# A change to a kernel

A Trainium2 kernel in Tile for eight cores. Each change is traced through the code before it is run; then its result is given, and at the end why.

## The inputs

From the reference program:

~~~python
kernel_name = 'mk_adaln_d1_jaxref_r8_c57417'
~~~

The reference program's inputs, by name, type and shape, before any split over the cores:

~~~text
L0_attn_x: bfloat16 [4, 512, 256]
L0_attn_wq_codes: bfloat16 [256, 2048]
L0_attn_wq_scales: bfloat16 [8, 2048]
L0_attn_bq: bfloat16 [2048]
L0_attn_wk_codes: bfloat16 [256, 2048]
L0_attn_wk_scales: bfloat16 [8, 2048]
L0_attn_bk: bfloat16 [2048]
L0_attn_wv_codes: bfloat16 [256, 2048]
L0_attn_wv_scales: bfloat16 [8, 2048]
L0_attn_bv: bfloat16 [2048]
L0_attn_wo_codes: bfloat16 [2048, 256]
L0_attn_wo_scales: bfloat16 [64, 256]
L0_attn_bo: bfloat16 [256]
L0_ffn_W: bfloat16 [256, 256]
L0_ffn_gate_w: bfloat16 [8, 256]
L0_ffn_A: bfloat16 [8, 16, 256]
L0_ffn_B: bfloat16 [8, 256, 16]
L0_c: bfloat16 [4, 256]
L0_wmod: bfloat16 [256, 1536]
~~~

## The kernel

This version passes the check below. Parts that the changes do not touch are left out, as marked.

~~~python
import concourse.bass as bass
import concourse.tile as tile
from concourse import mybir
from concourse.libnrt import (
    PhysicalAddress,
    get_dma_mask_from_physical,
    logical_to_physical_core_id,
)
F32 = mybir.dt.float32
F16 = mybir.dt.float16
BF = mybir.dt.bfloat16
ALU = mybir.AluOpType
ACTF = mybir.ActivationFunctionType
AX = mybir.AxisListType.X
POOL = mybir.EngineType.Pool
SCALE = 1.0 / float(128.0**0.5)
HPB = ("core_a", "core_b")
def input_shard_spec():
    cols = (None, "hbm")
    return {
        "L0_attn_x": (HPB, None, None),
        "L0_attn_wq_codes": cols,
# ... lines 23 to 33 left out
    }
def _peer(arm, rank):
    logical = arm.logical - arm.logical % 8 + rank
    phys = logical_to_physical_core_id(logical, arm.node_id_4, trn_type="TRN2")
    mask = get_dma_mask_from_physical(int(arm) % 128, phys)
    return PhysicalAddress.from_phys(phys, node_id=arm.node_id_4), mask
def _mask(arm, src, dst):
    base = arm.logical - arm.logical % 8
    ids = [logical_to_physical_core_id(base + r, arm.node_id_4, trn_type="TRN2") for r in (src, dst)]
    return get_dma_mask_from_physical(ids[0] % 128, ids[1])
def kernel(tc: tile.TileContext, ins: dict, outs: list) -> None:
# ... lines 45 to 47 left out
    with (
        tc.tile_pool(name="const", bufs=1) as cp,
        tc.tile_pool(name="work", bufs=2) as wp,
        tc.tile_pool(name="ps_s", bufs=3, space=bass.MemoryType.PSUM) as ps_s,
        tc.tile_pool(name="ps_t", bufs=2, space=bass.MemoryType.PSUM) as ps_t,
        tc.tile_pool(name="ps_o", bufs=1, space=bass.MemoryType.PSUM) as ps_o,
        tc.tile_pool(name="ps_ot", bufs=1, space=bass.MemoryType.PSUM) as ps_ot,
        tc.tile_pool(name="ps_y", bufs=1, space=bass.MemoryType.PSUM) as ps_y,
    ):
        ENG = mybir.EngineType
        x_sb = cp.tile([128, 4, 256], BF, name="x_sb")
        cc_ = cp.tile([128, 2], BF, name="cc_")
        c01 = cp.tile([128, 4], F32, name="c01")
        wma = cp.tile([128, 2, 512], BF, name="wma")
        wmb = cp.tile([128, 2, 1024], BF, name="wmb")
# ... lines 63 to 66 left out
        for n in ("k", "q", "v"):
            codes[n] = cp.tile([128, 2, 1024], BF, name=f"codes_{n}")
            scb[n] = cp.tile([128, 1024], BF, name=f"scb_{n}")
            w16[n] = cp.tile([128, 2, 1024], F16, name=f"w16_{n}")
        def load_w(eng, n, f0, f1):
            cs = slice(f0 * 512, f1 * 512)
            eng.dma_start(
                out=codes[n][:, :, cs], in_=g[f"w{n}_codes"].rearrange("(p j) n -> p j n", j=2)[:, :, cs]
            )
            eng.dma_start(
                out=scb[n][:, cs],
                in_=g[f"w{n}_scales"][:, cs].unsqueeze(1).broadcast_to([8, 16, (f1 - f0) * 512]),
            )
        def dequant(eng, n, f):
            cs = slice(f * 512, f * 512 + 512)
            eng.tensor_tensor(
                w16[n][:, :, cs], codes[n][:, :, cs],
                scb[n][:, cs].unsqueeze(1).broadcast_to([128, 2, 512]), op=ALU.mult,
            )
        def mod_cols(wm, first, name, step):
            pm = ps_y.tile([128, 256], F32, name="pm", tag="y")
# ... lines 88 to 98 left out
            t = cp.tile([128, 4], F32, name=name)
            nc.vector.tensor_tensor(t[:], pm[:, 0:4], c01[:], op=ALU.add)
            return t
        def stats(src, name):
            n = src.shape[1]
            st = wp.tile([128, n, 6], F32, name=f"st_{name}")
            mv = wp.tile([128, n, 2], F32, name=f"mv_{name}")
            for t in range(n):
                nc.vector.bn_stats(st[:, t], src[:, t])
            for t in range(n):
                nc.vector.bn_aggr(mv[:, t], st[:, t])
            rs = wp.tile([128, n], F32, name=f"rs_{name}")
            nc.scalar.activation(rs[:], mv[:, :, 1], ACTF.Ln, bias=eps[:], scale=1.0)
            nc.scalar.activation(rs[:], rs[:], ACTF.Exp, scale=-0.5)
            return mv, rs
        ones16 = cp.tile([128, 128], F16, name="ones16")
        eps = cp.tile([128, 1], F32, name="eps")
        zer = cp.tile([128, 512], F16, name="zer")
        ident = cp.tile([128, 128], F16, name="ident")
        identb = cp.tile([128, 128], BF, name="identb")
        en = cp.tile([128, 2], F32, name="en")
        silu = cp.tile([128, 2], F16, name="silu")
        xn = cp.tile([128, 4, 256], F16, name="xn")
        hT = cp.tile([128, 2, 512], F16, name="hT")
        V = cp.tile([128, 4, 8, 129], F16, name="V")
        codes_o = cp.tile([128, 8, 256], BF, name="codes_o")
        sco = cp.tile([128, 8, 256], BF, name="sco")
        x_own = cp.tile([128, 2, 256], BF, name="x_own")
        bo_b = cp.tile([128, 256], BF, name="bo_b")
        rows = cp.tile([24, 128], BF, name="rows")
        fw = cp.tile([128, 2, 256], BF, name="fw")
        fa = cp.tile([128, 256], BF, name="fa")
        fg = cp.tile([8, 256], BF, name="fg")
        fb = cp.tile([128, 2, 8, 16], BF, name="fb")
        cols = cp.tile([128, 24], F32, name="cols")
        bqs = cp.tile([128, 8], F32, name="bqs")
        bvc = cp.tile([128, 8], F16, name="bvc")
        with tc.manual_schedule():
# ... lines 137 to 152 left out
            for b in range(4):
                nc.sync.dma_start(
                    out=sco[b * 32 : b * 32 + 32], in_=scv[b].unsqueeze(0).broadcast_to([32, 8, 256])
                )
            nc.sync.dma_start(out=fw[:], in_=g["ffn_W"].rearrange("(j p) n -> p j n", p=128))
# ... lines 158 to 166 left out
            nc.gpsimd.affine_select(
                out=ident[:], in_=ones16[:], compare_op=ALU.is_equal, fill=0.0, base=0,
                pattern=[[-1, 128]], channel_multiplier=1,
            )
# ... lines 171 to 174 left out
            par_v = nc.vector.snap(nc.vector.partition_id() % 2)
            nc.gpsimd.memset(c01[:, 0:2], 0.0)
            nc.gpsimd.memset(c01[:, 2:4], 1.0)
            wps = ps_o.tile([128, 512], F32, name="wps", tag="o")
            def warm(n, w=512):
                for _ in range(n):
                    nc.tensor.matmul(
                        wps[:, 0:w], lhsT=ones16[:], rhs=zer[:, 0:w], start=True, stop=True
                    )
            warm(9)
            nc.vector.tensor_copy(identb[:], ident[:])
            mvs, rss_ = [], []
            for hf in range(2):
                mv = cp.tile([128, 2, 2], F32, name=f"mv1_{hf}")
                st = cp.tile([128, 2, 6], F32, name=f"st1_{hf}")
                rs = cp.tile([128, 2], F32, name=f"rs1_{hf}")
# ... lines 191 to 194 left out
                if hf == 0:
                    nc.gpsimd.tensor_scalar(en[:], cc_[:], -1.0, 80.0, op0=ALU.mult, op1=ALU.min)
                    nc.scalar.activation(en[:], en[:], ACTF.Exp)
                    nc.gpsimd.tensor_scalar(en[:], en[:], 1.0, None, op0=ALU.add)
                nc.scalar.activation(rs[:], mv[:, :, 1], ACTF.Ln, bias=eps[:], scale=1.0)
                nc.scalar.activation(rs[:], rs[:], ACTF.Exp, scale=-0.5)
                mvs.append(mv)
                rss_.append(rs)
            nb = cp.tile([128, 2], F32, name="nb")
            def norm_v(t):
                mv, rs = mvs[t // 2], rss_[t // 2]
                nc.vector.tensor_scalar(
                    xn[:, t], x_sb[:, t], mv[:, t % 2, 0:1], rs[:, t % 2 : t % 2 + 1],
                    op0=ALU.subtract, op1=ALU.mult,
                )
            def norm_a(t):
                mv, rs = mvs[t // 2], rss_[t // 2]
                b = nb[:, t // 2 : t // 2 + 1]
                nc.vector.scalar_tensor_tensor(
                    b, mv[:, 1, 0:1], -1.0, rs[:, 1:2], op0=ALU.mult, op1=ALU.mult
                )
                nc.scalar.activation(xn[:, t], x_sb[:, t], ACTF.Identity, bias=b, scale=rs[:, 1:2])
# ... lines 217 to 222 left out
            ph = [ps_t.tile([128, 512], F16, name=f"ph{j}", tag="pt") for j in range(2)]
            def tr(t):
                for j in range(2):
                    nc.tensor.transpose(
                        ph[j][:, t * 128 : (t + 1) * 128], xn[:, t, j::2], ident[:]
                    )
            tr(0)
# ... lines 230 to 236 left out
            for hf in range(2):
                dst = slice(hf * 256, hf * 256 + 256)
                off_v, off_a = ((p * 256 if hf else (1 - p) * 256) for p in (par_v, par_a))
                nc.vector.tensor_scalar(
                    hT[:, 0, dst], ph[0][:, bass.ds(off_v, 256)],
                    moda[:, 2:3], moda[:, 0:1], op0=ALU.mult, op1=ALU.add,
                )
                nc.scalar.activation(
                    hT[:, 1, dst], ph[1][:, bass.ds(off_a, 256)], ACTF.Identity,
                    bias=moda[:, 1:2], scale=moda[:, 3:4],
                )
            pr = ps_ot.tile([128, 1024], BF, name="pr", tag="ot")
            nc.tensor.transpose(pr[:, 0:24], rows[:], identb[0:24, 0:24])
            warm(3)
            nc.vector.tensor_copy(cols[:], pr[:, 0:24])
            nc.vector.tensor_scalar(bqs[:], cols[:, 8:16], SCALE, None, op0=ALU.mult)
            dequant(nc.vector, "q", 0)
            dequant(nc.vector, "v", 0)
# ... lines 255 to 258 left out
            nc.gpsimd.dma_start(
                out=x_own[:],
                in_=g["x"][0, bass.ds(par_g * 256, 256), :].rearrange("(t p) d -> p t d", p=128),
            )
            nc.gpsimd.dma_start(out=bo_b[:], in_=g["bo"][None, :].broadcast_to([128, 256]))
            nc.gpsimd.dma_start(out=fg[:], in_=g["ffn_gate_w"][:, :])
            nc.gpsimd.memset(V[:, :, :, 128:129], 1.0)
        mb = cp.tile([128, 4, 2], F32, name="mb")
        modb = mb[:].rearrange("p a b -> p (a b)")[:, 2:6]
        ga16 = cp.tile([128, 256], F16, name="ga16")
        wos = cp.tile([128, 8, 256], F16, name="wos")
        wo16 = cp.tile([128, 8, 256], F16, name="wo16")
        brow = cp.tile([128, 256], F16, name="brow")
        gbo = cp.tile([128, 256], F16, name="gbo")
        fws = cp.tile([128, 2, 256], F16, name="fws")
        fas = cp.tile([128, 256], F16, name="fas")
        fgs = cp.tile([8, 256], F16, name="fgs")
        fbs = cp.tile([128, 2, 128], F16, name="fbs")
        wallc = cp.tile([128, 2, 392], F16, name="wallc")
        sbh = cp.tile([128, 4], F16, name="sbh")
        sbw = cp.tile([128, 392], F32, name="sbw")
        mnw = cp.tile([128, 392], F32, name="mnw")
        wall = cp.tile([128, 2, 520], F16, name="wall")
        def mod_b():
            pm = ps_y.tile([128, 256], F32, name="pmb", tag="y")
            for m in range(8):
                for j in range(2):
                    nc.tensor.matmul(
                        pm[:, m : m + 1], lhsT=wmb[:, j, m * 128 : m * 128 + 128],
                        rhs=silu[:, j : j + 1], start=(j == 0), stop=(j == 1),
                    )
            nc.vector.tensor_copy(mb[:], pm[:, 0:8].rearrange("p (a b) -> p a b", b=2))
            nc.vector.tensor_scalar(mb[:, 2], mb[:, 2], 1.0, None, op0=ALU.add)
            gg = mb[:, 0::3]
            g2 = cp.tile([128, 2, 2], F32, name="g2")
            sg = cp.tile([128, 2, 2], F32, name="sg")
            nc.vector.tensor_scalar(sg[:], gg, 0.0, 0.5, op0=ALU.is_ge, op1=ALU.subtract)
            nc.vector.tensor_scalar(g2[:], gg, 2.0, None, op0=ALU.mult)
            nc.vector.scalar_tensor_tensor(g2[:], g2[:], -1.0, g2[:], op0=ALU.mult, op1=ALU.max)
            nc.vector.scalar_tensor_tensor(gg, g2[:], 0.5, sg[:], op0=ALU.max, op1=ALU.mult)
            dg = cp.tile([128, 2, 128], F16, name="dg")
            for j in range(2):
                nc.vector.tensor_scalar(dg[:, j], ident[:], mb[:, 0, j : j + 1], None, op0=ALU.mult)
            return dg
        def mod_c(dg):
            pg = ps_y.tile([128, 256], F32, name="pg", tag="y")
            nc.tensor.matmul(
                pg[:], lhsT=ones16[:], rhs=dg[:].rearrange("p a b -> p (a b)"), start=True, stop=True
            )
            nc.scalar.activation(ga16[:], pg[:], ACTF.Copy)
        def ffn_prep():
            for j in range(2):
                nc.gpsimd.tensor_scalar(
                    fws[:, j], fw[:, j], mb[:, 3, j : j + 1], 1.0, op0=ALU.mult, op1=ALU.mult
                )
                nc.gpsimd.tensor_scalar(
                    fbs[:, j], fb[:, j].rearrange("p e r -> p (e r)"), mb[:, 3, j : j + 1], 16.0,
                    op0=ALU.mult, op1=ALU.mult,
                )
            nc.gpsimd.tensor_copy(fas[:], fa[:])
            nc.gpsimd.tensor_copy(fgs[:], fg[:])
            nc.gpsimd.tensor_copy(sbh[:], modb)
        def ffn_rows(k):
            p = ps_s.tile([128, 392], F32, name="psb", tag="s")
            for j in range(2):
                c = 2 * k + j
                nc.tensor.matmul(
                    p[:], lhsT=sbh[:, c : c + 1].broadcast_to([128, 128]), rhs=wall[:, j, 0:392],
                    start=(j == 0), stop=(j == 1),
                )
            if k:
                nc.scalar.activation(mnw[:], p[:], ACTF.Copy, scale=1.0 / 256)
            else:
                nc.scalar.activation(sbw[:], p[:], ACTF.Copy)
        def ffn_centre(j):
            t = wp.tile([128, 392], F32, name="wsc")
            nc.gpsimd.tensor_scalar(
                t[:], wall[:, j, 0:392], modb[:, 2 + j : 3 + j], 1.0, op0=ALU.mult, op1=ALU.mult
            )
            nc.gpsimd.tensor_tensor(wallc[:, j], t[:], mnw[:], op=ALU.subtract)
        def wo_first(q):
            sl = slice(2 * q, 2 * q + 2)
            nc.gpsimd.tensor_tensor(wos[:, sl], codes_o[:, sl], sco[:, sl], op=ALU.mult)
        def wo_second(q):
            sl = slice(2 * q, 2 * q + 2)
            nc.gpsimd.tensor_tensor(
                wo16[:, sl], wos[:, sl], ga16[:].unsqueeze(1).broadcast_to([128, 2, 256]),
                op=ALU.mult,
            )
        def bias_row():
            pb = ps_s.tile([128, 512], F32, name="pb", tag="s")
            for h in range(8):
                nc.tensor.matmul(
                    pb[:, 0:256], lhsT=bvc[:, h : h + 1].broadcast_to([128, 128]), rhs=wo16[:, h],
                    start=(h == 0), stop=False,
                )
            nc.tensor.matmul(pb[:, 0:256], lhsT=ident[:], rhs=gbo[:], start=False, stop=True)
            nc.scalar.activation(brow[:], pb[:, 0:256], ACTF.Copy)
        def ffn_weights(j):
            pf = ps_s.tile([128, 520], F16, name="pf", tag="s")
            cs = slice(j * 128, (j + 1) * 128)
            for o_ in range(2):
                nc.tensor.transpose(pf[:, o_ * 128 : (o_ + 1) * 128], fws[:, o_, cs], ident[:])
            nc.tensor.transpose(pf[:, 256:264], fgs[:, cs], ident[0:8, 0:8])
            nc.tensor.transpose(pf[:, 264:392], fas[:, cs], ident[:])
            nc.tensor.transpose(pf[:, 392:520], fbs[:, j], ident[:])
            nc.vector.tensor_copy(wall[:, j], pf[:])
        KT = cp.tile([128, 8, 512], F16, name="KT")
        QT = cp.tile([128, 8, 512], F16, name="QT")
        def proj(n, h):
            if True:
                p = ps_s.tile([128, 512], F32, name="pkq", tag="s")
                for j in range(2):
                    nc.tensor.matmul(
                        p[:], lhsT=w16[n][:, j, h * 128 : (h + 1) * 128], rhs=hT[:, j],
                        start=(j == 0), stop=(j == 1),
                    )
                if n == "k":
                    nc.scalar.activation(
                        KT[:, h], p[:], ACTF.Identity, bias=cols[:, h : h + 1], scale=1.0
                    )
                elif h < 4:
                    nc.vector.tensor_scalar(
                        QT[:, h], p[:], SCALE, bqs[:, h : h + 1], op0=ALU.mult, op1=ALU.add
                    )
                else:
                    nc.scalar.activation(
                        QT[:, h], p[:], ACTF.Identity, bias=bqs[:, h : h + 1], scale=SCALE
                    )
        def proj_v(f, t):
            p = ps_t.tile([128, 512], F32, name="pv", tag="pt")
            for j in range(2):
                nc.tensor.matmul(
                    p[:], lhsT=hT[:, j, t * 128 : (t + 1) * 128],
                    rhs=w16["v"][:, j, f * 512 : (f + 1) * 512], start=(j == 0), stop=(j == 1),
                )
            dst = V[:, t, f * 4 : f * 4 + 4, 0:128]
            src = p[:].rearrange("p (h d) -> p h d", d=128)
            if (f, t) in ((0, 1), (1, 1), (1, 2), (1, 3)):
                nc.scalar.activation(dst, src, ACTF.Copy)
            else:
                nc.vector.tensor_copy(dst, src)
        U = {}
        units = [(qt, hp) for qt in (0, 2, 1, 3) for hp in range(4)]
        nu = len(units)
        def st_a(u, heads=(0, 1)):
            qt, hp = u
            d = U.setdefault(u, {})
            if heads[0] == 0:
                d["pexp"] = wp.tile([128, 2, 512], F16, name="pexp", bufs=3)
                d["nm"] = wp.tile([128, 2], F32, name="nm", bufs=4)
            nm = d["nm"]
            for i in heads:
                h = hp * 2 + i
                s = ps_s.tile([128, 512], F32, name="s", tag="s")
                nc.tensor.matmul(
                    s[:], lhsT=QT[:, h, qt * 128 : (qt + 1) * 128], rhs=KT[:, h], start=True, stop=True
                )
                nc.vector.tensor_reduce(nm[:, i : i + 1], s[:], AX, ALU.max, negate=True)
                nc.scalar.activation(
                    d["pexp"][:, i], s[:], ACTF.Exp, bias=nm[:, i : i + 1], scale=1.0
                )
        def st_b(u):
            d = U[u]
            pt = ps_t.tile([128, 2, 512], F16, name="pt", tag="pt")
            for i in range(2):
                for j in range(4):
                    nc.tensor.transpose(
                        pt[:, i, j * 128 : (j + 1) * 128], d["pexp"][:, i, j * 128 : (j + 1) * 128], ident[:]
                    )
            d["ptsb"] = wp.tile([128, 2, 512], F16, name="ptsb", bufs=3)
            nc.vector.tensor_copy(d["ptsb"][:], pt[:])
        def st_c(u):
            qt, hp = u
            d = U[u]
            pool, tag = (ps_s, "s") if u == units[-2] else (ps_o, "o")
            o = d["o"] = pool.tile([128, 2, 129], F32, name="o", tag=tag)
            for i in range(2):
                h = hp * 2 + i
                for j in range(4):
                    nc.tensor.matmul(
                        o[:, i], lhsT=d["ptsb"][:, i, j * 128 : (j + 1) * 128], rhs=V[:, j, h],
                        start=(j == 0), stop=(j == 3),
                    )
            rc = d["rc"] = wp.tile([128, 2, 1], F32, name="rc", bufs=4)
            nc.vector.reciprocal(rc[:], o[:, :, 128:129])
            d["on"] = wp.tile([128, 2, 128], F16, name="on", bufs=3)
            if u in (units[0], units[-3]):
                nc.vector.tensor_tensor(
                    d["on"][:], o[:, :, 0:128], rc[:].broadcast_to([128, 2, 128]), op=ALU.mult
                )
        def st_n(u):
            d = U[u]
            if u != units[0]:
                for i in range(2):
                    nc.scalar.activation(
                        d["on"][:, i], d["o"][:, i, 0:128], ACTF.Copy, scale=d["rc"][:, i]
                    )
        L = {}
        def last_b(i):
            d = U[units[-1]]
            pt = ps_t.tile([128, 512], F16, name="ptl", tag="pt")
            for j in range(4):
                nc.tensor.transpose(
                    pt[:, j * 128 : (j + 1) * 128], d["pexp"][:, i, j * 128 : (j + 1) * 128], ident[:]
                )
            t = L["p", i] = wp.tile([128, 512], F16, name=f"ptl{i}")
            nc.vector.tensor_copy(t[:], pt[:])
        def last_c():
            d = U[units[-1]]
            o = ps_s.tile([128, 2, 129], F32, name="ol", tag="s")
            for i in range(2):
                for j in range(4):
                    nc.tensor.matmul(
                        o[:, i], lhsT=L["p", i][:, j * 128 : (j + 1) * 128], rhs=V[:, j, 6 + i],
                        start=(j == 0), stop=(j == 3),
                    )
            rc = wp.tile([128, 2, 1], F32, name="rcl")
            nc.vector.reciprocal(rc[:], o[:, :, 128:129])
            d["on"] = wp.tile([128, 2, 128], F16, name="on", bufs=3)
            nc.vector.tensor_tensor(
                d["on"][:], o[:, :, 0:128], rc[:].broadcast_to([128, 2, 128]), op=ALU.mult
            )
        def st_t(u):
            d = U[u]
            pool, tag = (ps_t, "pt") if u == units[-1] else (ps_ot, "ot")
            ot = d["ot"] = pool.tile([128, 2, 128], F16, name="ot", tag=tag)
            for i in range(2):
                nc.tensor.transpose(ot[:, i], d["on"][:, i], ident[:])
        def st_e(u):
            d = U[u]
            d["osb"] = wp.tile([128, 2, 128], F16, name="osb", bufs=3)
            if u == units[-1]:
                nc.vector.tensor_copy(d["osb"][:], d["ot"][:])
            else:
                nc.scalar.activation(d["osb"][:], d["ot"][:], ACTF.Copy)
        Y = {}
        xob = cp.tile([128, 2, 256], F16, name="xob")
        def st_y(u):
            qt, hp = u
            d = U.pop(u)
            if hp == 0 and qt < 3:
                Y[qt] = ps_y.tile([128, 256], F32, name="y", tag="y")
            if hp == 0 and qt == 3:
                Y[3] = [
                    ps_y.tile([128, 128], F32, name="y3a", tag="y"),
                    ps_s.tile([128, 128], F32, name="y3b", tag="s"),
                ]
            def mm(lhsT, rhs, start, stop):
                if qt < 3:
                    nc.tensor.matmul(Y[qt][:], lhsT=lhsT, rhs=rhs, start=start, stop=stop)
                else:
                    for c in range(2):
                        nc.tensor.matmul(
                            Y[3][c][:], lhsT=lhsT, rhs=rhs[:, c * 128 : (c + 1) * 128],
                            start=start, stop=stop,
                        )
            for i in range(2):
                osb = d["osb"][:, i]
                mm(osb, wo16[:, hp * 2 + i], hp == 0 and i == 0, qt == 3 and hp == 3 and i == 1)
            if qt < 2 and hp == 3:
                mm(ident[:], brow[:], False, True)
            if qt == 2 and hp == 3:
                mm(ident[:], xob[:, 0], False, False)
                mm(ident[:], recv[:, 0], False, True)
            if qt == 3 and hp == 1:
                mm(ident[:], xob[:, 1], False, False)
            if qt == 3 and hp == 2:
                mm(ident[:], recv[:, 1], False, False)
        ysend = cp.tile([128, 2, 256], F16, name="ysend")
        recv = cp.tile([128, 2, 256], F16, name="recv")
        F = {0: {}, 1: {}}
        def f_stats(t):
            d = F[t]
            mv = d["mv"] = wp.tile([128, 2], F32, name="mv2")
            if t == 0:
                st = wp.tile([128, 6], F32, name="st2")
                nc.vector.bn_stats(st[:], d["x2"][:])
            else:
                st = wp.tile([128, 2, 6], F32, name="st3")
                x2h = d["x2h"] = wp.tile([128, 256], F16, name="x2h")
                nc.vector.bn_stats(st[:, 1], Y[3][1][:])
                nc.scalar.activation(x2h[:, 0:128], Y[3][0][:], ACTF.Copy)
                nc.vector.bn_stats(st[:, 0], Y[3][0][:])
                nc.scalar.activation(x2h[:, 128:256], Y[3][1][:], ACTF.Copy)
            nc.vector.bn_aggr(mv[:], st[:])
        def f_rstd(t):
            d = F[t]
            rs = d["rs"] = wp.tile([128, 1], F32, name="rs2")
            nc.scalar.activation(rs[:], d["mv"][:, 1:2], ACTF.Ln, bias=eps[:], scale=1.0)
            nc.scalar.activation(rs[:], rs[:], ACTF.Exp, scale=-0.5)
        def f_copy(t):
            d = F[t]
            x2 = d["x2"] = wp.tile([128, 256], F32, name="x2")
            if t == 0:
                nc.scalar.activation(x2[:], Y[2][:], ACTF.Copy)
            else:
                for c in range(2):
                    nc.scalar.activation(x2[:, c * 128 : (c + 1) * 128], Y[3][c][:], ACTF.Copy)
        def f_half(t):
            d = F[t]
            d["x2h"] = wp.tile([128, 256], F16, name="x2h")
            nc.gpsimd.tensor_copy(d["x2h"][:], d["x2"][:])
        def f_x2s(t):
            d = F[t]
            d["x2s"] = wp.tile([128, 256], F32, name="x2s")
            nc.gpsimd.tensor_tensor(d["x2s"][:], d["x2"][:], sbw[:, 0:256], op=ALU.add)
        def f_mm0(t):
            d = F[t]
            f = ps_s.tile([128, 392], F32, name="f0", tag="s")
            for j in range(2):
                nc.tensor.matmul(f[:], lhsT=d["xT"][:, j], rhs=wallc[:, j], start=(j == 0), stop=(j == 1))
            fs = wp.tile([128, 392], F32, name="fs")
            nc.scalar.activation(fs[:], f[:], ACTF.Copy, scale=d["rs"][:])
            nc.gpsimd.tensor_tensor(fs[:, 256:392], fs[:, 256:392], sbw[:, 256:392], op=ALU.add)
            d["lg"], d["hA"] = fs[:, 256:264], fs[:, 264:392]
            pre = wp.tile([128, 256], F32, name="pre")
            nc.gpsimd.tensor_tensor(pre[:], fs[:, 0:256], d["x2s"][:], op=ALU.add)
            d["pre"] = pre
        def f_tr(t):
            d = F[t]
            p2 = d["p2"] = ps_t.tile([128, 2, 128], F16, name="p2", tag="pt")
            for j in range(2):
                nc.tensor.transpose(p2[:, j], d["x2h"][:, j * 128 : (j + 1) * 128], ident[:])
        def f_xT(t):
            d = F[t]
            d["xT"] = wp.tile([128, 2, 128], F16, name="xT")
            if t == 0:
                nc.scalar.activation(d["xT"][:], d["p2"][:], ACTF.Copy)
            else:
                nc.vector.tensor_copy(d["xT"][:], d["p2"][:])
        def f_mm(t):
            d = F[t]
            xT = d["xT"]
            f = d["f"] = ps_s.tile([128, 512], F32, name="f", tag="s")
            f1 = ps_s.tile([128, 256], F32, name="f1", tag="s")
# ... lines 595 to 603 left out
        def f_lg(t):
            d = F[t]
            if t == 1:
                lg = wp.tile([128, 8], F32, name="lg")
                nc.vector.scalar_tensor_tensor(
                    lg[:], d["f"][:, 0:8], d["rs"][:], sbw[:, 256:264], op0=ALU.mult, op1=ALU.add
                )
                d["lg"] = lg[:]
            lg = d["lg"]
            nm1 = wp.tile([128, 1], F32, name="nm1")
            nc.vector.tensor_reduce(nm1[:], lg, AX, ALU.max, negate=True)
            ex = d["ex"] = wp.tile([128, 8], F32, name="ex")
            nc.scalar.activation(ex[:], lg, ACTF.Exp, bias=nm1[:], scale=1.0)
            m8 = d["m8"] = wp.tile([128, 8], F32, name="m8")
            nc.vector.max(m8[:], lg)
        def f_hA(t):
            d = F[t]
            hA = wp.tile([128, 128], F16, name="hA")
            d["hA"] = hA[:]
            nc.vector.scalar_tensor_tensor(
                hA[:], d["f"][:, 8:136], d["rs"][:], sbw[:, 264:392], op0=ALU.mult, op1=ALU.add
            )
        def f_pre(t):
            d = F[t]
            p0 = wp.tile([128, 256], F32, name="p0")
            nc.scalar.activation(p0[:], d["f1"], ACTF.Copy, scale=d["rs"][:])
            pre = d["pre"] = wp.tile([128, 256], F32, name="pre")
            nc.gpsimd.tensor_tensor(pre[:], p0[:], d["x2s"][:], op=ALU.add)
        def f_hw(t):
            d = F[t]
            em = wp.tile([128, 8], F32, name="em")
            ss = d["ss"] = wp.tile([128, 1], F32, name="ss")
            nc.vector.scalar_tensor_tensor(
                em[:], d["lg"], d["m8"][:, 1:2], d["ex"][:], op0=ALU.is_ge, op1=ALU.mult,
                accum_out=ss[:],
            )
            hw = wp.tile([128, 8, 16], F16, name="hw")
            nc.vector.tensor_tensor(
                hw[:], d["hA"].rearrange("p (e r) -> p e r", r=16),
                em[:].unsqueeze(2).broadcast_to([128, 8, 16]), op=ALU.mult,
            )
            d["hw"] = hw
        def f_p3(t):
            d = F[t]
            p3 = d["p3"] = ps_t.tile([128, 128], F16, name="p3", tag="pt")
            nc.tensor.transpose(p3[:], d["hw"][:].rearrange("p e r -> p (e r)"), ident[:])
        def f_hwT(t):
            d = F[t]
            rss = d["rss"] = wp.tile([128, 1], F32, name="rss")
            hwT = d["hwT"] = wp.tile([128, 128], F16, name="hwT")
            if t == 0:
                nc.scalar.activation(hwT[:], d["p3"][:], ACTF.Copy)
            else:
                nc.vector.tensor_copy(hwT[:], d["p3"][:])
            nc.vector.reciprocal(rss[:], d["ss"][:])
        def f_phw(t):
            d = F[t]
            ph_ = d["ph"] = ps_s.tile([128, 512], F32, name="phw", tag="s")
            nc.tensor.matmul(ph_[:, 0:256], lhsT=d["hwT"][:], rhs=wall[:, :, 392:520], start=True, stop=True)
        def f_x3(t):
            d = F[t]
            x3 = d["x3"] = cp.tile([128, 256], BF, name=f"x3_{t}")
            nc.vector.scalar_tensor_tensor(
                x3[:], d["ph"][:, 0:256], d["rss"][:], d["pre"][:], op0=ALU.mult, op1=ALU.add
            )
        def warm_tail():
            w = ps_o.tile([128, 512], F32, name="wt", tag="o")
            for _ in range(18):
                nc.tensor.matmul(w[:, 0:128], lhsT=ones16[:], rhs=zer[:, 0:128], start=True, stop=True)
        gath = cp.tile([128, 2, 8, 256], BF, name="gath")
        with tc.collective(
            replica_groups=[list(range(8))], shared_outs=[recv[:], gath[:]], sems=4
        ) as cc:
            def gather(t):
                sem = cc.sems[2 + t]
                x3 = F[t]["x3"]
                for arm in tc.SwitchCoreId([POOL]):
                    rank = arm.logical % 8
                    if rank == 0:
                        nc.gpsimd.tensor_copy(gath[:, t, 0], x3[:])
                        total = sum(bin(_mask(arm, r, 0)).count("1") for r in range(1, 8))
                        cc.wait_inc(sem, total, acquire=[gath[:, t]])
                    else:
                        pa, mask = _peer(arm, 0)
                        cc.remote_dma(
                            gath[:, t, rank], x3[:], remote_sem=sem, pid=pa.pnc,
                            routing_id=pa.rid, dma_engine_mask=mask,
                        )
            def send_half(t):
                for arm in tc.SwitchCoreId([POOL]):
                    pa, mask = _peer(arm, (arm.logical % 8) ^ 1)
                    cc.remote_dma(
                        recv[:, t], ysend[:, t], remote_sem=cc.sems[t], pid=pa.pnc,
                        routing_id=pa.rid, dma_engine_mask=mask,
                    )
                    if arm.logical % 8 and t == 0:
                        nc.gpsimd.memset(gath[:], 0.0)
                    cc.wait_inc(cc.sems[t], bin(mask).count("1"), acquire=[recv[:, t]])
            def on(k, f):
                if 0 <= k < nu:
                    f(units[k])
            def after_y(k):
                if 0 <= k < nu and units[k][1] == 3:
                    qt = units[k][0]
                    if qt < 2:
                        nc.scalar.activation(ysend[:, qt], Y[qt][:], ACTF.Copy)
                        send_half(qt)
            def step(i):
                pr = i < 3
                fs = FS.get(i, ((), (), ()))
                on(i - 3, st_n)
                if i == 0:
                    st_a(units[0], (0,))
                    proj_v(0, 0)
                    st_a(units[0], (1,))
                    proj_v(0, 1)
                else:
                    on(i, st_a)
                for f in fs[0]:
                    f(0)
                on(i - 1, st_b)
                if i == 2:
                    nc.vector.tensor_copy(bvc[:], cols[:, 16:24])
                    M["dg"] = mod_b()
                for f in fs[1]:
                    f(0)
                on(i - 3, st_t)
                if pr:
                    proj("k", 2 * i + 2)
                on(i - 2, st_c)
                if pr:
                    proj("q", 2 * i + 2)
                if 0 < i < 4:
                    proj_v(i // 2, 2 * (i % 2))
                on(i - 3, st_e)
                if pr:
                    proj("k", 2 * i + 3)
                on(i - 4, st_y)
                if pr:
                    proj("q", 2 * i + 3)
                if 0 < i < 4:
                    proj_v(i // 2, 2 * (i % 2) + 1)
                if i == 2:
                    mod_c(M["dg"])
                    for q in range(4):
                        wo_second(q)
                    nc.gpsimd.tensor_scalar(gbo[:], bo_b[:], 0.5, None, op0=ALU.mult)
                    nc.gpsimd.tensor_tensor(gbo[:], gbo[:], ga16[:], op=ALU.mult)
                    ffn_prep()
                if i in (7, 8):
                    ffn_weights(i - 7)
                if i in (9, 10):
                    ffn_rows(10 - i)
                if i == 9:
                    ffn_centre(0)
                    ffn_centre(1)
                if i == 5:
                    bias_row()
                if i == 6:
                    nc.gpsimd.tensor_tensor(xob[:], x_own[:], brow[:].unsqueeze(1).broadcast_to([128, 2, 256]), op=ALU.add)
                after_y(i - 4)
                for f in fs[2]:
                    f(0)
            M = {}
            FS = {
                11: ((), (), (f_copy, f_half)),
                12: ((), (), (f_tr,)),
# ... lines 771 to 773 left out
            with tc.manual_schedule():
# ... lines 775 to 779 left out
                for i in range(nu - 1):
                    step(i)
                n = nu - 1
                on(n - 3, st_n)
                on(n, st_a)
                on(n - 1, st_b)
                on(n - 3, st_t)
                on(n - 2, st_c)
                on(n - 3, st_e)
                last_b(0)
                on(n - 4, st_y)
                after_y(n - 4)
                last_b(1)
                on(n - 2, st_t)
                on(n - 2, st_e)
                on(n - 1, st_c)
                f_lg(0)
                on(n - 1, st_n)
                last_c()
                on(n - 3, st_y)
                f_hw(0)
                on(n - 1, st_t)
                on(n - 1, st_e)
                on(n, st_t)
                on(n, st_e)
                on(n - 2, st_y)
                f_p3(0)
                on(n - 1, st_y)
                f_hwT(0)
                on(n, st_y)
                f_phw(0)
                f_stats(1)
# ... lines 812 to 819 left out
                f_x2s(1)
                f_lg(1)
                f_hA(1)
                f_pre(1)
                f_hw(1)
                f_p3(1)
                f_hwT(1)
                f_phw(1)
                f_x3(1)
# ... lines 829 to 833 left out
~~~

## The check

Each version is built for the chip and then run in the instruction-level simulator with its race detector on. The run must end, and the outputs must be finite and agree with the reference within bounds. A version can fail by a data race, a semaphore race, a deadlock, NaN or inf, wrong values, a read of memory that it has not written, or a refusal by the build. The simulator fills memory that was never written with NaN and refuses most reads of bytes that still belong to an earlier tile. Tile gives a tile its slot at its first write; tiles of one tag take their slots in the order in which the code first writes them, while other ready work may be reordered; a deadlock over slots is found when the kernel is built.

## Change 1, to the kernel above

~~~diff
--- before.py
+++ after.py
@@ -50,8 +50,7 @@
         tc.tile_pool(name="work", bufs=2) as wp,
         tc.tile_pool(name="ps_s", bufs=3, space=bass.MemoryType.PSUM) as ps_s,
         tc.tile_pool(name="ps_t", bufs=2, space=bass.MemoryType.PSUM) as ps_t,
-        tc.tile_pool(name="ps_o", bufs=1, space=bass.MemoryType.PSUM) as ps_o,
-        tc.tile_pool(name="ps_ot", bufs=1, space=bass.MemoryType.PSUM) as ps_ot,
+        tc.tile_pool(name="ps_o", bufs=2, space=bass.MemoryType.PSUM) as ps_o,
         tc.tile_pool(name="ps_y", bufs=1, space=bass.MemoryType.PSUM) as ps_y,
     ):
         ENG = mybir.EngineType
@@ -120,7 +119,7 @@
         silu = cp.tile([128, 2], F16, name="silu")
         xn = cp.tile([128, 4, 256], F16, name="xn")
         hT = cp.tile([128, 2, 512], F16, name="hT")
-        V = cp.tile([128, 4, 8, 129], F16, name="V")
+        V = cp.tile([128, 4, 8, 128], F16, name="V")
         codes_o = cp.tile([128, 8, 256], BF, name="codes_o")
         sco = cp.tile([128, 8, 256], BF, name="sco")
         x_own = cp.tile([128, 2, 256], BF, name="x_own")
@@ -175,7 +174,7 @@
             par_v = nc.vector.snap(nc.vector.partition_id() % 2)
             nc.gpsimd.memset(c01[:, 0:2], 0.0)
             nc.gpsimd.memset(c01[:, 2:4], 1.0)
-            wps = ps_o.tile([128, 512], F32, name="wps", tag="o")
+            wps = ps_s.tile([128, 512], F32, name="wps", tag="s")
             def warm(n, w=512):
                 for _ in range(n):
                     nc.tensor.matmul(
@@ -245,7 +244,7 @@
                     hT[:, 1, dst], ph[1][:, bass.ds(off_a, 256)], ACTF.Identity,
                     bias=moda[:, 1:2], scale=moda[:, 3:4],
                 )
-            pr = ps_ot.tile([128, 1024], BF, name="pr", tag="ot")
+            pr = ps_o.tile([128, 1024], BF, name="pr", tag="o")
             nc.tensor.transpose(pr[:, 0:24], rows[:], identb[0:24, 0:24])
             warm(3)
             nc.vector.tensor_copy(cols[:], pr[:, 0:24])
@@ -262,7 +261,6 @@
             )
             nc.gpsimd.dma_start(out=bo_b[:], in_=g["bo"][None, :].broadcast_to([128, 256]))
             nc.gpsimd.dma_start(out=fg[:], in_=g["ffn_gate_w"][:, :])
-            nc.gpsimd.memset(V[:, :, :, 128:129], 1.0)
         mb = cp.tile([128, 4, 2], F32, name="mb")
         modb = mb[:].rearrange("p a b -> p (a b)")[:, 2:6]
         ga16 = cp.tile([128, 256], F16, name="ga16")
@@ -279,6 +277,7 @@
         sbw = cp.tile([128, 392], F32, name="sbw")
         mnw = cp.tile([128, 392], F32, name="mnw")
         wall = cp.tile([128, 2, 520], F16, name="wall")
+        M = {}
         def mod_b():
             pm = ps_y.tile([128, 256], F32, name="pmb", tag="y")
             for m in range(8):
@@ -330,12 +329,15 @@
                 nc.scalar.activation(mnw[:], p[:], ACTF.Copy, scale=1.0 / 256)
             else:
                 nc.scalar.activation(sbw[:], p[:], ACTF.Copy)
-        def ffn_centre(j):
-            t = wp.tile([128, 392], F32, name="wsc")
-            nc.gpsimd.tensor_scalar(
-                t[:], wall[:, j, 0:392], modb[:, 2 + j : 3 + j], 1.0, op0=ALU.mult, op1=ALU.mult
-            )
-            nc.gpsimd.tensor_tensor(wallc[:, j], t[:], mnw[:], op=ALU.subtract)
+        def ffn_centre(k):
+            j = k // 2
+            if k % 2 == 0:
+                t = M["wsc"] = wp.tile([128, 392], F32, name="wsc")
+                nc.gpsimd.tensor_scalar(
+                    t[:], wall[:, j, 0:392], modb[:, 2 + j : 3 + j], 1.0, op0=ALU.mult, op1=ALU.mult
+                )
+            else:
+                nc.gpsimd.tensor_tensor(wallc[:, j], M["wsc"][:], mnw[:], op=ALU.subtract)
         def wo_first(q):
             sl = slice(2 * q, 2 * q + 2)
             nc.gpsimd.tensor_tensor(wos[:, sl], codes_o[:, sl], sco[:, sl], op=ALU.mult)
@@ -392,7 +394,7 @@
                     p[:], lhsT=hT[:, j, t * 128 : (t + 1) * 128],
                     rhs=w16["v"][:, j, f * 512 : (f + 1) * 512], start=(j == 0), stop=(j == 1),
                 )
-            dst = V[:, t, f * 4 : f * 4 + 4, 0:128]
+            dst = V[:, t, f * 4 : f * 4 + 4]
             src = p[:].rearrange("p (h d) -> p h d", d=128)
             if (f, t) in ((0, 1), (1, 1), (1, 2), (1, 3)):
                 nc.scalar.activation(dst, src, ACTF.Copy)
@@ -405,8 +407,9 @@
             qt, hp = u
             d = U.setdefault(u, {})
             if heads[0] == 0:
-                d["pexp"] = wp.tile([128, 2, 512], F16, name="pexp", bufs=3)
+                d["pexp"] = wp.tile([128, 2, 512], F16, name="pexp", bufs=4)
                 d["nm"] = wp.tile([128, 2], F32, name="nm", bufs=4)
+                d["sum"] = [wp.tile([128, 1], F32, name=f"sum{i}", bufs=4) for i in range(2)]
             nm = d["nm"]
             for i in heads:
                 h = hp * 2 + i
@@ -416,7 +419,16 @@
                 )
                 nc.vector.tensor_reduce(nm[:, i : i + 1], s[:], AX, ALU.max, negate=True)
                 nc.scalar.activation(
-                    d["pexp"][:, i], s[:], ACTF.Exp, bias=nm[:, i : i + 1], scale=1.0
+                    d["pexp"][:, i], s[:], ACTF.Exp, bias=nm[:, i : i + 1], scale=1.0,
+                    accum_out=d["sum"][i][:],
+                )
+        def st_r(u, eng, heads=(0, 1)):
+            d = U[u]
+            for i in heads:
+                rc = wp.tile([128, 1], F32, name=f"rc{i}", bufs=4)
+                nc.vector.reciprocal(rc[:], d["sum"][i][:])
+                eng.tensor_scalar(
+                    d["pexp"][:, i], d["pexp"][:, i], rc[:], 1.0, op0=ALU.mult, op1=ALU.mult
                 )
         def st_b(u):
             d = U[u]
@@ -432,28 +444,17 @@
             qt, hp = u
             d = U[u]
             pool, tag = (ps_s, "s") if u == units[-2] else (ps_o, "o")
-            o = d["o"] = pool.tile([128, 2, 129], F32, name="o", tag=tag)
+            o = d["o"] = pool.tile([128, 2, 128], F32, name="o", tag=tag)
             for i in range(2):
-                h = hp * 2 + i
                 for j in range(4):
                     nc.tensor.matmul(
-                        o[:, i], lhsT=d["ptsb"][:, i, j * 128 : (j + 1) * 128], rhs=V[:, j, h],
+                        o[:, i], lhsT=V[:, j, hp * 2 + i], rhs=d["ptsb"][:, i, j * 128 : (j + 1) * 128],
                         start=(j == 0), stop=(j == 3),
                     )
-            rc = d["rc"] = wp.tile([128, 2, 1], F32, name="rc", bufs=4)
-            nc.vector.reciprocal(rc[:], o[:, :, 128:129])
-            d["on"] = wp.tile([128, 2, 128], F16, name="on", bufs=3)
-            if u in (units[0], units[-3]):
-                nc.vector.tensor_tensor(
-                    d["on"][:], o[:, :, 0:128], rc[:].broadcast_to([128, 2, 128]), op=ALU.mult
-                )
-        def st_n(u):
+        def st_e(u):
             d = U[u]
-            if u != units[0]:
-                for i in range(2):
-                    nc.scalar.activation(
-                        d["on"][:, i], d["o"][:, i, 0:128], ACTF.Copy, scale=d["rc"][:, i]
-                    )
+            d["osb"] = wp.tile([128, 2, 128], F16, name="osb", bufs=3)
+            nc.scalar.activation(d["osb"][:], d["o"][:], ACTF.Copy)
         L = {}
         def last_b(i):
             d = U[units[-1]]
@@ -464,34 +465,18 @@
                 )
             t = L["p", i] = wp.tile([128, 512], F16, name=f"ptl{i}")
             nc.vector.tensor_copy(t[:], pt[:])
-        def last_c():
-            d = U[units[-1]]
-            o = ps_s.tile([128, 2, 129], F32, name="ol", tag="s")
-            for i in range(2):
-                for j in range(4):
-                    nc.tensor.matmul(
-                        o[:, i], lhsT=L["p", i][:, j * 128 : (j + 1) * 128], rhs=V[:, j, 6 + i],
-                        start=(j == 0), stop=(j == 3),
-                    )
-            rc = wp.tile([128, 2, 1], F32, name="rcl")
-            nc.vector.reciprocal(rc[:], o[:, :, 128:129])
-            d["on"] = wp.tile([128, 2, 128], F16, name="on", bufs=3)
-            nc.vector.tensor_tensor(
-                d["on"][:], o[:, :, 0:128], rc[:].broadcast_to([128, 2, 128]), op=ALU.mult
-            )
-        def st_t(u):
-            d = U[u]
-            pool, tag = (ps_t, "pt") if u == units[-1] else (ps_ot, "ot")
-            ot = d["ot"] = pool.tile([128, 2, 128], F16, name="ot", tag=tag)
-            for i in range(2):
-                nc.tensor.transpose(ot[:, i], d["on"][:, i], ident[:])
-        def st_e(u):
-            d = U[u]
-            d["osb"] = wp.tile([128, 2, 128], F16, name="osb", bufs=3)
-            if u == units[-1]:
-                nc.vector.tensor_copy(d["osb"][:], d["ot"][:])
+        def last_c(i):
+            o = ps_o.tile([128, 128], F32, name="ol", tag="o")
+            for j in range(4):
+                nc.tensor.matmul(
+                    o[:], lhsT=V[:, j, 6 + i], rhs=L["p", i][:, j * 128 : (j + 1) * 128],
+                    start=(j == 0), stop=(j == 3),
+                )
+            t = L["o", i] = wp.tile([128, 128], F16, name=f"osl{i}")
+            if i == 0:
+                nc.scalar.activation(t[:], o[:], ACTF.Copy)
             else:
-                nc.scalar.activation(d["osb"][:], d["ot"][:], ACTF.Copy)
+                nc.vector.tensor_copy(t[:], o[:])
         Y = {}
         xob = cp.tile([128, 2, 256], F16, name="xob")
         def st_y(u):
@@ -514,7 +499,7 @@
                             start=start, stop=stop,
                         )
             for i in range(2):
-                osb = d["osb"][:, i]
+                osb = L["o", i][:] if u == units[-1] else d["osb"][:, i]
                 mm(osb, wo16[:, hp * 2 + i], hp == 0 and i == 0, qt == 3 and hp == 3 and i == 1)
             if qt < 2 and hp == 3:
                 mm(ident[:], brow[:], False, True)
@@ -698,6 +683,9 @@
                     )
                     if arm.logical % 8 and t == 0:
                         nc.gpsimd.memset(gath[:], 0.0)
+            def recv_half(t):
+                for arm in tc.SwitchCoreId([POOL]):
+                    pa, mask = _peer(arm, (arm.logical % 8) ^ 1)
                     cc.wait_inc(cc.sems[t], bin(mask).count("1"), acquire=[recv[:, t]])
             def on(k, f):
                 if 0 <= k < nu:
@@ -711,26 +699,26 @@
             def step(i):
                 pr = i < 3
                 fs = FS.get(i, ((), (), ()))
-                on(i - 3, st_n)
                 if i == 0:
                     st_a(units[0], (0,))
                     proj_v(0, 0)
                     st_a(units[0], (1,))
                     proj_v(0, 1)
                 else:
-                    on(i, st_a)
+                    st_a(units[i], (0,))
+                    st_r(units[i - 1], nc.vector if i - 1 in SV else nc.gpsimd)
+                    st_a(units[i], (1,))
                 for f in fs[0]:
                     f(0)
-                on(i - 1, st_b)
+                on(i - 2, st_b)
                 if i == 2:
                     nc.vector.tensor_copy(bvc[:], cols[:, 16:24])
                     M["dg"] = mod_b()
                 for f in fs[1]:
                     f(0)
-                on(i - 3, st_t)
                 if pr:
                     proj("k", 2 * i + 2)
-                on(i - 2, st_c)
+                on(i - 3, st_c)
                 if pr:
                     proj("q", 2 * i + 2)
                 if 0 < i < 4:
@@ -754,9 +742,10 @@
                     ffn_weights(i - 7)
                 if i in (9, 10):
                     ffn_rows(10 - i)
-                if i == 9:
-                    ffn_centre(0)
-                    ffn_centre(1)
+                if 9 <= i < 13:
+                    ffn_centre(i - 9)
+                if i == 10:
+                    recv_half(0)
                 if i == 5:
                     bias_row()
                 if i == 6:
@@ -764,7 +753,7 @@
                 after_y(i - 4)
                 for f in fs[2]:
                     f(0)
-            M = {}
+            SV = (0, 1, 2, 3, 4, 5)
             FS = {
                 11: ((), (), (f_copy, f_half)),
                 12: ((), (), (f_tr,)),
@@ -780,32 +769,33 @@
                 for i in range(nu - 1):
                     step(i)
                 n = nu - 1
-                on(n - 3, st_n)
-                on(n, st_a)
-                on(n - 1, st_b)
-                on(n - 3, st_t)
-                on(n - 2, st_c)
+                st_a(units[n], (0,))
+                st_r(units[n - 1], nc.vector)
+                st_a(units[n], (1,))
+                on(n - 2, st_b)
+                on(n - 3, st_c)
                 on(n - 3, st_e)
-                last_b(0)
+                st_r(units[n], nc.vector, (0,))
                 on(n - 4, st_y)
                 after_y(n - 4)
+                on(n - 1, st_b)
+                f_lg(0)
+                last_b(0)
+                on(n - 2, st_c)
+                on(n - 2, st_e)
+                st_r(units[n], nc.vector, (1,))
+                on(n - 1, st_c)
                 last_b(1)
-                on(n - 2, st_t)
-                on(n - 2, st_e)
-                on(n - 1, st_c)
-                f_lg(0)
-                on(n - 1, st_n)
-                last_c()
+                on(n - 1, st_e)
                 on(n - 3, st_y)
                 f_hw(0)
-                on(n - 1, st_t)
-                on(n - 1, st_e)
-                on(n, st_t)
-                on(n, st_e)
+                last_c(0)
+                f_p3(0)
+                last_c(1)
                 on(n - 2, st_y)
-                f_p3(0)
+                f_hwT(0)
+                recv_half(1)
                 on(n - 1, st_y)
-                f_hwT(0)
                 on(n, st_y)
                 f_phw(0)
                 f_stats(1)
~~~

### Trace

1. The diff in order.
- Pools: `ps_o` goes to `bufs=2` and `ps_ot` is removed.
- `V` loses its 129th column and the `memset` of ones. `wps` moves to `ps_s`/"s", and `pr` to `ps_o`/"o".
- `M = {}` moves up. `ffn_centre` is cut into four quarters using `M["wsc"]`.
- `proj_v` writes `V[:, t, f*4:f*4+4]`.
- `st_a`: `pexp` gets `bufs=4`, new `sum0`/`sum1` are filled by `accum_out`. New `st_r` scales `pexp` in place.
- `st_c` swaps its operands. `st_n`, `st_t` and `on` are removed. `st_e` copies `o`. `last_c(i)` writes `L["o", i]`, and `st_y` reads it.
- `send_half` loses its wait to `recv_half`.
- `step` and the tail are shifted: `st_b` runs at i-2, `st_c` at i-3.

2. PSUM banks. Before: 3+2+1+1+1 = 8. After: `ps_s` 3, `ps_t` 2, `ps_o` 2, `ps_y` 1 = 8. `pr` is 1024 BF = 2048 B, exactly one bank. `o` is 2*128*4 = 1024 B. The sum fits.

3. Does `wps` in "s" starve that tag? It holds one of three slots until its last warm matmul, leaving two for other "s" tiles, each consumed soon after it is written. The printed `warm` calls precede the units. Calls in omitted lines cannot be seen, but one held slot still leaves two. `pr` is read by the copy to `cols` and perhaps by nothing more; two "o" slots remain enough.

4. Orientation of `st_c`. A matmul gives lhsT.T @ rhs. lhsT = `V[:, j, h]` is [keys, d], and rhs = `ptsb[:, i, j*128..]` is [keys, queries], because `st_b` transposed `pexp` [queries, keys]. The result is [d, queries], summed over j = 0..3. Formerly `ot` was the transpose of `on` [queries, d], hence also [d, queries]. `st_y` uses `osb` as lhsT against `wo16` [d, 256]. The layout matches.

5. Accumulation groups in `o`: i=0 runs j=0..3 to its end before i=1 starts. The Trainium skill says `first_mm` clears bits and not data, so the second start leaves the finished first half intact. Closed.

6. Normalisation. `accum_out=d["sum"][i][:]` gives the sum over 512 keys per query in F32; the skill's ScalarE page states that an ACTIVATE has an accumulator output along the free dimension. `rc` is its reciprocal, [128,1], per query partition. `pexp` holds queries on partitions, so `tensor_scalar` by `rc[:]` then 1.0 normalises correct rows. The row maximum is exp(0)=1 before scaling, so sums lie in 1..512 and F16 values stay representable. The removed ones column is thereby replaced. No remaining line indexes column 128 of `V`.

7. Engine legality of `st_r`: units 0..5 use VectorE, 6..13 GpSimd, 14 and 15 VectorE in the tail. All operands (`pexp`, `rc`) are SBUF tiles, so GpSimd touches no PSUM. Input and output are the identical range, not a shifted overlap. The dependency from `rc` (VectorE) to GpSimd is a tile dependency that Tile tracks.

8. Loop by hand.
- Step 0: `st_a` of unit 0 in two calls; `heads[0]==0` only in the first, so the dictionary entry is made once.
- Step 1: `st_a(units[1],(0,))`, `st_r(units[0])`, head 1.
- Step 2: `st_b(units[0])`, after its scaling.
- Step 3: `st_c(units[0])`, then `st_e(units[0])`, which follows it in the code.
- Step 4: `st_y(units[0])`.
- Step 14: `st_r(13)`, `st_b(12)`, `st_c(11)`, `st_e(11)`, `st_y(10)`.

V at step 3: `proj_v(0,0..3)` are emitted in steps 0 and 1, so heads 0..3 are written. Heads 4..7 finish in step 3 with (1,2),(1,3); unit 2 first reads them in step 5.

9. Slots. `pexp`: at step i units i, i-1, i-2 are live, three of four. `sum`: live from step i to i+1, with four slots. `ptsb`: written at step i for i-2 and read for i-3, two of three. `osb`: written for i-3 and read for i-4, two of three. "o": `st_c` and `st_e` are adjacent, so one or two of two. SBUF growth is about +2048 for `pexp`, +1024 for `osl0/1`, -1536 for `on`, -64 for `V`, plus small scalars: under 2.5 KiB. The total cannot be formed.

10. Tail, n=15.
- `st_a(15)` and `st_r(14)`, then `st_b(13)`, `st_c(12)`, `st_e(12)`.
- `st_r(15,(0,))`, then `st_y(11)`, `after_y(11)`.
- `st_b(14)` comes after `st_r(14)`.
- `last_b(0)` comes after head 0 scaling.
- `st_c(13)`, `st_e(13)`, then `st_r(15,(1,))`.
- `st_c(14)` in "s", and `last_b(1)` after head 1 scaling.
- `st_e(14)`, `st_y(12)`, `last_c(0)`, `last_c(1)`, `st_y(13)`, `st_y(14)`, `st_y(15)`.

`st_y(15)` reads `L["o", i][:]`, both written; `d["osb"]` is not evaluated because of the conditional. `U.pop` of unit 15 follows both `last_b` calls, and `last_c` does not use `U`. Heads 6+i are right for hp=3.

11. Do the tail slots cycle? "s": the two scores of unit 15 are consumed by reduce and exp; `o` of unit 14 is freed by `st_e(14)`; then `y3b`, then `phw`. The old code had an extra `ol` here, so pressure falls. "pt": each transposed tile is copied at once, and `p3` is freed by `f_hwT`. "o": two `ol` tiles, each copied at once. "y": `Y[1]` is freed by `after_y(11)` before `Y[3]` at `st_y(12)`. For the tiles named here, each release precedes the demand in code order. `f_mm` is partly left out, but its place is unmoved.

12. `f_lg(0)` moves ahead of `last_b(0)`. `f_tr(0)` is at step 12, and every `FS` key used by the loop is at most 14, so `f_mm0` in the omitted entries must already have been traced there to give `d["lg"]`. Its reads are of `fs`, nothing newly reordered against it.

13. `ffn_centre`: step 9 runs k=0, after `ffn_rows(1)` writes `mnw`. Step 10 runs k=1, `wallc[:, 0]`. Step 11 runs k=2, step 12 k=3, `wallc[:, 1]`. `M` exists before the first call, and the second `M = {}` is gone. Could `f_mm0(0)` read `wallc` sooner? It needs `xT`, from `p2`, made by `f_tr` at the end of step 12, after k=3. Closed.

14. Collective. `send_half(0)` at step 7 (unit 3) and `recv_half(0)` at step 10; the first read of `recv[:, 0]` is in `st_y(units[7])`, step 11. `send_half(1)` is at `after_y(11)` in the tail; `recv_half(1)` precedes `on(n - 1, st_y)`, unit 14 with qt=3, hp=2, which reads `recv[:, 1]`. `acquire=[recv[:, t]]` ties the read to the wait. Each half has its own semaphore and the wait counts the same mask.

15. Can the moved waits close a cycle between peers? Each core's send at step 7 depends on nothing received, and its send for t=1 depends on `Y[1]`, which uses `brow` and not `recv`. Program order does put Pool's wait for half 0 between them, but that wait is met by the peer's step 7. No cycle. The `gath` memset remains on nonzero ranks, before the later gather, and the remote DMA sources `ysend[:, t]` are each written once.

16. No fault was found. The riskiest new access is the in-place scaling of `pexp` before its transpose; `on(i - 2, st_b)` after `st_r(units[i - 1])` one step earlier closes it. The remaining doubt is SBUF space and omitted lines. The forecast is a pass.

Verdict before the run: it passes the check (chance of passing: 86 in 100).

### Result

The version passed the check.

## Why change 1 passed

A near version deadlocked:

~~~text
concourse.bass_interp.DeadlockException: Deadlock detected!
Tile pm_235 (needed by I-236, InstMatmult from kernel.py::94) is waiting for a slot of tag 'y' of pool 'ps_y' (bufs=1); all of that tag's slots are held by wps_190.
If the tiles on a line above must be live at the same time, raise bufs= for their tag or give some of them another tag.
Core 0, ins I-237, InstMatmult from kernel.py::94 deadlocked waiting for instruction I-236, InstMatmult from kernel.py::94 to start in instruction I-237
Core 0, ins I-238, InstMatmult from kernel.py::94 deadlocked waiting for instruction I-237, InstMatmult from kernel.py::94 to start in instruction I-238
~~~

From that version to this one:

~~~diff
--- before.py
+++ after.py
@@ -175,5 +175,5 @@
             nc.gpsimd.memset(c01[:, 0:2], 0.0)
             nc.gpsimd.memset(c01[:, 2:4], 1.0)
-            wps = ps_y.tile([128, 512], F32, name="wps", tag="y")
+            wps = ps_s.tile([128, 512], F32, name="wps", tag="s")
             def warm(n, w=512):
                 for _ in range(n):
~~~

The easiest place to break is the new home of `wps`. Its slot cannot be released after `warm(9)`, because `warm(3)` writes the same tile again, after `pr` is transposed. Any tile first written between those calls needs a slot that `wps` does not hold.

Here that tile is `pm`, from `mod_cols`, with `tag="y"` in the one-slot pool `ps_y`. The `mod_cols` calls are left out, but `hT` reads `moda` before `warm(3)`, so `moda` likely comes from `mod_cols`.

The near version has `wps = ps_y.tile([128, 512], F32, name="wps", tag="y")`. The message says `pm_235`, needed by I-236, waits for tag 'y', whose only slot `wps_190` holds. I-237 and I-238, from the same source line, wait behind I-236. The likely cycle: `pm` waits for the release of `wps`, which needs `warm(3)`, queued behind the `pm` matmuls on TensorE.

The passing line is `wps = ps_s.tile([128, 512], F32, name="wps", tag="s")`. `pm` then gets "y", and `wps` takes one of three "s" slots, leaving two. In the kernel before the change, `ps_o` tag "o" kept the two apart.

The deciding rule, that a live tile keeps its slot and a tag has only `bufs` slots, comes from the message. The build stopped there, so nothing reached a chip.

The trace in hindsight. Step 3 decided it: it asked whether `wps` starves "s" and counted two free slots. It did not set `warm(9)` and `warm(3)` against `pm`, so the "y" side of the risk went unnamed, and it rested partly on left-out calls. Step 12 placed `f_mm0` in left-out `FS` entries by inference.

Step 15 is false in "Program order does put Pool's wait for half 0 between them". `cc.wait_inc` by default executes nothing and holds no engine; later accesses of `recv[:, 0]` wait, first in `st_y` of unit 7. Its conclusion stands, since both peers' step 7 sends need no received data.

The pass settles the SBUF total that step 9 left open, and, for the simulator only, the left-out lines.

To carry over. When a PSUM scratch tile moves to another tag, find its last access as well as its first write, and check that every tile first written in between still has a free slot in its own tag.
